# A change to a kernel

A Trainium2 kernel in Tile for eight cores. Each change is traced through the code before it is run; then its result is given, and at the end why.

## The inputs

From the reference program:

~~~python
kernel_name = 'mk_xattn_ffn_d1_seqx_r2_35db0b'
~~~

The reference program's inputs, by name, type and shape, before any split over the cores:

~~~text
x: bfloat16 [8, 1024, 512]
ctx_1024: bfloat16 [8, 64, 512]
L0_xattn_ln_l_w: bfloat16 [512]
L0_xattn_ln_l_b: bfloat16 [512]
L0_xattn_ln_c_w: bfloat16 [512]
L0_xattn_ln_c_b: bfloat16 [512]
L0_xattn_Wq: bfloat16 [512, 1024]
L0_xattn_Wkv: bfloat16 [512, 2048]
L0_xattn_Wo: bfloat16 [1024, 512]
L0_xattn_bo: bfloat16 [512]
L0_ffn_clip_x: bfloat16 [1]
L0_ffn_clip_down: bfloat16 [1]
L0_ffn_w_gate: bfloat16 [1408, 512]
L0_ffn_w_up: bfloat16 [1408, 512]
L0_ffn_w_down: bfloat16 [512, 1408]
~~~

## The kernel

This version passes the check below.

~~~python
from concourse import bass, mybir
from concourse.libnrt import (
    PhysicalAddress,
    get_dma_mask_from_physical,
    logical_to_physical_core_id,
)
F32 = mybir.dt.float32
BF16 = mybir.dt.bfloat16
I16 = mybir.dt.int16
ALU = mybir.AluOpType
ACT = mybir.ActivationFunctionType
AX = mybir.AxisListType
ENG = mybir.EngineType
P = 128
TOK = 1024
NT = TOK // P
DIM = 512
KD = DIM // P
H = 16
D = 64
S = 64
INNER = H * D
FF = 1408
NI = FF // P
EPS = 1e-5
QMAX = 127.0
GROUPS = [list(range(8))]
PW = 4 * KD * P
PD = NI * 64
O_SC = PW + PD
O_SD = O_SC + 8
PAY = O_SD + 2 * 64
def input_shard_spec():
    ax = ("core_a", "core_b", "hbm")
    return {
        "x": (ax, None, None),
        "ctx_1024": (ax, None, None),
        "L0_ffn_w_down": (ax, None),
    }
class Region:
    def __init__(self, pool, at):
        self.pool, self.at = pool, at
    def tile(self, shape, dtype, name):
        n = mybir.dt.size(dtype)
        for d in shape[1:]:
            n *= d
        off = self.at
        self.at += -(-n // 32) * 32
        return self.pool.tile(shape, dtype, name=name, offset=off)
def kernel(tc, ins, outs):
    nc = tc.nc
    out = outs[0]
    x_d = ins["x"][0]
    ctx_d = ins["ctx_1024"][0]
    PSUM = bass.MemoryType.PSUM
    pid_sp = nc.sync.partition_id()
    with (
        tc.tile_pool(name="const", bufs=1) as cp,
        tc.tile_pool(name="small", bufs=2) as sp,
        tc.tile_pool(name="big", bufs=1) as big_pool,
    ):
        lnv = cp.tile([16, P], BF16, name="lnv")
        for n, key in enumerate(("ln_c_w", "ln_c_b", "ln_l_w", "ln_l_b")):
            (nc.sync if n == 0 else nc.scalar).dma_start(
                lnv[4 * n:4 * n + 4, :], ins["L0_xattn_" + key][:].rearrange("(k p) -> k p", p=P)
            )
        clips = cp.tile([1, 2], BF16, name="clips")
        nc.scalar.dma_start(clips[:, 0:1], ins["L0_ffn_clip_x"][:].unsqueeze(0))
        nc.scalar.dma_start(clips[:, 1:2], ins["L0_ffn_clip_down"][:].unsqueeze(0))
        ident = cp.tile([P, P], BF16, name="ident")
        nc.gpsimd.memset(ident[:], 0.0)
        nc.gpsimd.affine_select(
            out=ident[:], in_=ident[:], compare_op=ALU.not_equal, fill=1.0, base=0,
            pattern=[[-1, P]], channel_multiplier=1,
        )
        ones_row = cp.tile([1, P], F32, name="ones_row")
        nc.gpsimd.memset(ones_row[:], 1.0)
        frac = cp.tile([1, P], BF16, name="frac")
        nc.gpsimd.memset(frac[:], 0.5)
        nhalf = cp.tile([P, NT], F32, name="nhalf")
        nc.gpsimd.memset(nhalf[:], -0.5)
        identf = cp.tile([P, P], F32, name="identf")
        ones64 = cp.tile([64, P], F32, name="ones64")
        x2 = cp.tile([P, NT, DIM], F32, name="x2")
        am = cp.tile([P, NT], F32, name="am")
        wall = cp.tile([P, 8, PAY], BF16, name="wall")
        sig = cp.tile([1, 2], F32, name="sig")
        sgr = cp.tile([1, 2, P], F32, name="sgr")
        gx = cp.tile([1, 8], F32, name="gx")
        gh = cp.tile([1, 8], F32, name="gh")
        dummy = cp.tile([1, 2], F32, name="dummy")
        big = big_pool
        pa = Region(big, 16 * 1024)
        with (
            tc.tile_pool(name="wk", bufs=2) as wk,
            tc.tile_pool(name="psA", bufs=2, space=PSUM) as ps,
        ):
            def ps_sc(shape, dtype):
                return ps.tile(shape, dtype, name="sc", tag="sc", bufs=4)
            def ps_et(shape, dtype):
                return ps.tile(shape, dtype, name="et", tag="et", bufs=2)
            def ps_av(shape, dtype):
                return ps.tile(shape, dtype, name="av", tag="av", bufs=2)
            ctx = pa.tile([S, DIM], BF16, name="ctx")
            nc.sync.dma_start(ctx[:], ctx_d)
            x = pa.tile([P, NT, DIM], BF16, name="x")
            xr = x_d.rearrange("(p t) d -> p t d", p=P)
            nc.sync.dma_start(x[:, 0:2, :], xr[:, 0:2, :])
            nc.sync.dma_start(x[:, 2:4, :], xr[:, 2:4, :])
            wkv_d = ins["L0_xattn_Wkv"][:, :].rearrange("(k p) n -> p k n", p=P)
            wq_d = ins["L0_xattn_Wq"][:, :].rearrange("(k p) n -> p k n", p=P)
            wq = big_pool.tile([P, KD, INNER], BF16, name="wq", offset=0)
            wk_s = big_pool.tile([P, KD, INNER], BF16, name="wk_s", offset=8 * 1024)
            nc.sync.dma_start(wk_s[:], wkv_d[:, :, 0:INNER])
            nc.sync.dma_start(wq[:], wq_d)
            nc.sync.dma_start(x[:, 4:8, :], xr[:, 4:8, :])
            w4 = pa.tile([P, 4, DIM], BF16, name="w4")
            t1 = 8 + pid_sp * 3 // 8
            for n, key in enumerate(("L0_ffn_w_gate", "L0_ffn_w_up")):
                wd = ins[key]
                nc.sync.dma_start(w4[:, 2 * n, :], wd[bass.ds(pid_sp * P, P), :])
                nc.sync.dma_start(w4[:, 2 * n + 1, :], wd[bass.ds(t1 * P, P), :])
            wdn = pa.tile([64, FF], BF16, name="wdn")
            nc.sync.dma_start(wdn[:], ins["L0_ffn_w_down"][:, :])
            wv_s = pa.tile([P, KD, INNER], BF16, name="wv_s")
            nc.sync.dma_start(wv_s[:], wkv_d[:, :, INNER:2 * INNER])
            bo = pa.tile([1, DIM], BF16, name="bo")
            nc.sync.dma_start(bo[:], ins["L0_xattn_bo"][:].unsqueeze(0))
            wo = pa.tile([P, 8, DIM], BF16, name="wo")
            nc.sync.dma_start(wo[:], ins["L0_xattn_Wo"][:, :].rearrange("(k p) n -> p k n", p=P))
            warm = pa.tile([P, DIM], BF16, name="warm")
            nc.vector.memset(warm[:], 0.0)
            def keep_warm(n):
                pw = ps_av([P, DIM], F32)
                for _ in range(n):
                    nc.tensor.matmul(pw[:], warm[:, 0:P], warm[:], start=True, stop=True)
            kb = pa.tile([P, 8, P], BF16, name="kb")
            vb = pa.tile([P, 8, P], BF16, name="vb")
            nc.gpsimd.memset(kb[:], 0.0)
            nc.gpsimd.tensor_copy(identf[:], ident[:])
            nc.gpsimd.memset(ones64[:], 1.0)
            nc.gpsimd.memset(vb[:], 0.0)
            latT = pa.tile([P, KD, TOK], BF16, name="latT")
            lat = pa.tile([P, NT, DIM], BF16, name="lat")
            mv = pa.tile([P, NT, 2], F32, name="mv")
            rs = pa.tile([P, NT], F32, name="rs")
            lnp = pa.tile([P, 16], F32, name="lnp")
            ctxT = pa.tile([P, KD, S], BF16, name="ctxT")
            wqT = pa.tile([P, 8, DIM], BF16, name="wqT")
            a_s = pa.tile([P, KD, S * H], BF16, name="a_s")
            b_s = pa.tile([P, 8, DIM], BF16, name="b_s")
            pay = pa.tile([P, PAY], BF16, name="pay")
            payf = pay[:].bitcast(F32)
            es, scs, eTs = {}, {}, {}
            stats, pavs = {}, {}
            def lat_stats(t0, n):
                for t in range(t0, t0 + n):
                    st = sp.tile([P, 6], F32, name="st_x")
                    nc.vector.bn_stats(st[:], x[:, t, :])
                    nc.vector.bn_aggr(mv[:, t, :], st[:])
                sl = slice(t0, t0 + n)
                nc.vector.tensor_scalar(rs[:, sl], mv[:, sl, 1], 1.0 + EPS, EPS * EPS, ALU.mult, ALU.add)
                nc.gpsimd.tensor_tensor(rs[:, sl], rs[:, sl], nhalf[:, sl], ALU.pow)
            def lat_norm(t0, n):
                for t in range(t0, t0 + n):
                    nc.vector.tensor_scalar(
                        lat[:, t, :], x[:, t, :], mv[:, t, 0:1], rs[:, t:t + 1], ALU.subtract, ALU.mult
                    )
            def lat_trans(t0, n):
                per = 1024 // (n * P)
                for k0 in range(0, KD, per):
                    pt = ps_et([P, per, n * P], BF16)
                    for kk in range(per):
                        for tt in range(n):
                            nc.tensor.transpose(
                                pt[:, kk, tt * P:(tt + 1) * P], lat[:, t0 + tt, (k0 + kk) * P:(k0 + kk + 1) * P],
                                ident[:],
                            )
                    for kk in range(per):
                        k = k0 + kk
                        nc.scalar.activation(
                            latT[:, k, t0 * P:(t0 + n) * P], pt[:, kk, :], ACT.Identity,
                            scale=lnp[:, 8 + k:9 + k], bias=lnp[:, 12 + k:13 + k],
                        )
            def kv_blocks(dst, wsrc, scl):
                pk = ps_sc([P, 8, S], F32)
                for m in range(8):
                    for k in range(KD):
                        nc.tensor.matmul(
                            pk[:, m, :], wsrc[:, k, m * P:(m + 1) * P], ctxT[:, k, :],
                            start=(k == 0), stop=(k == KD - 1),
                        )
                d4 = dst[:].rearrange("p m (s b) -> p m s b", b=2)
                nc.vector.tensor_scalar(d4[0:64, :, :, 0], pk[0:64], scl, None, ALU.mult)
                nc.scalar.mul(d4[64:128, :, :, 1], pk[64:128], scl)
            def make_v():
                kv_blocks(vb, wv_s, 1.0)
            def make_b():
                for m in range(8):
                    pq = (ps_av if m % 2 == 0 else ps_et)([P, DIM], F32)
                    nc.tensor.matmul(pq[:], vb[:, m, :], wo[:, m, :], start=True, stop=(m > 0))
                    if m == 0:
                        nc.tensor.matmul(pq[:], frac[:], bo[:], start=False, stop=True)
                    nc.scalar.copy(b_s[:, m, :], pq[:])
            def scores(g):
                t0, n = groups[g]
                scs[g] = []
                for j in range(n):
                    t = t0 + j
                    hfs = [ps_sc([P, 512], F32) for _ in range(2)]
                    scs[g].append(hfs)
                    for k in range(KD):
                        for hf in range(2):
                            nc.tensor.matmul(
                                hfs[hf][:], latT[:, k, t * P:(t + 1) * P],
                                a_s[:, k, 512 * hf:512 * hf + 512],
                                start=(k == 0), stop=(k == KD - 1),
                            )
            def copy_scores(g):
                es[g] = wk.tile([P, 1, S * H], BF16, name="e", bufs=6)
                nc.scalar.copy(es[g][:, 0, 0:512], scs[g][0][0][:])
            def clip_scores(g):
                yield lambda: nc.vector.tensor_scalar(
                    es[g][:, 0, 512:1024], scs.pop(g)[0][1][:], 11.0, -11.0, ALU.min, ALU.max
                )
            def views(g):
                q = 8 * groups[g][1]
                ef = es[g][:, 0:groups[g][1], :].rearrange("p g c -> p (g c)")
                return q, ef, ef.rearrange("p (m s b) -> p m s b", m=q, b=2)
            def sub_max(g):
                q, ef, e4 = views(g)
                mx_t = wk.tile([P, 8, 32, 2], BF16, name="mx")
                mx = mx_t[:, 0:q]
                tt = nc.vector.tensor_tensor
                yield lambda: nc.vector.tensor_scalar(
                    ef[:, 0:512], ef[:, 0:512], 11.0, -11.0, ALU.min, ALU.max
                )
                yield lambda: tt(mx, e4[:, :, 0:32, :], e4[:, :, 32:64, :], ALU.max)
                for w in (16, 8, 4, 2, 1):
                    yield lambda: tt(mx[:, :, 0:w, :], mx[:, :, 0:w, :], mx[:, :, w:2 * w, :], ALU.max)
                yield lambda: tt(e4, e4, mx[:, :, 0:1, :].to_broadcast([P, q, S, 2]), ALU.subtract)
            def exponent(g):
                q, ef, e4 = views(g)
                nc.scalar.activation(ef, ef, ACT.Exp)
            def normalize(g):
                q, ef, e4 = views(g)
                tt = nc.vector.tensor_tensor
                sm_t = wk.tile([P, 8, 32, 2], BF16, name="sm")
                sm = sm_t[:, 0:q]
                sf_t = wk.tile([P, 8, 8, 2], F32, name="sf")
                sf = sf_t[:, 0:q]
                ri = wk.tile([P, 8, 1, 2], F32, name="ri")
                rib = wk.tile([P, 8, 1, 2], BF16, name="rib")
                yield lambda: tt(sm, e4[:, :, 0:32, :], e4[:, :, 32:64, :], ALU.add)
                yield lambda: tt(sm[:, :, 0:16, :], sm[:, :, 0:16, :], sm[:, :, 16:32, :], ALU.add)
                yield lambda: tt(sf, sm[:, :, 0:8, :], sm[:, :, 8:16, :], ALU.add)
                for w in (4, 2, 1):
                    yield lambda: tt(sf[:, :, 0:w, :], sf[:, :, 0:w, :], sf[:, :, w:2 * w, :], ALU.add)
                yield lambda: nc.vector.reciprocal(ri[:, 0:q], sf[:, :, 0:1, :])
                yield lambda: nc.vector.tensor_copy(rib[:, 0:q], ri[:, 0:q])
                yield lambda: tt(e4, e4, rib[:, 0:q].to_broadcast([P, q, S, 2]), ALU.mult)
            def in_turn(*lists):
                lists = list(lists)
                while lists:
                    for li in list(lists):
                        op = next(li, None)
                        if op is None:
                            lists.remove(li)
                        else:
                            op()
            def flip(g):
                t0, n = groups[g]
                e = es.pop(g)
                eTs[g] = []
                for j in range(n):
                    pet = ps_et([P, 8, P], BF16)
                    for m in range(8):
                        nc.tensor.transpose(pet[:, m, :], e[:, j, m * P:(m + 1) * P], ident[:])
                    eT = wk.tile([P, 8, P], BF16, name="eT", bufs=3)
                    nc.scalar.copy(eT[:], pet[:])
                    eTs[g].append(eT)
            def attend(g):
                t0, n = groups[g]
                for j in range(n):
                    t = t0 + j
                    pav = ps_av([P, DIM], F32)
                    nc.tensor.matmul(pav[:], ident[:], x[:, t, :], start=True, stop=False)
                    for m in range(8):
                        nc.tensor.matmul(pav[:], eTs[g][j][:, m, :], b_s[:, m, :], start=False, stop=(m == 7))
                    pavs[t] = pav
            sq = pa.tile([P, DIM], BF16, name="sq")
            nm = pa.tile([P, NT], F32, name="nm")
            ss = pa.tile([P, NT], F32, name="ss")
            nmr = pa.tile([P, NT], F32, name="nmr")
            def copy_x2(t):
                nc.scalar.activation(x2[:, t, :], pavs.pop(t)[:], ACT.Identity, accum_out=nm[:, t:t + 1])
                nc.gpsimd.tensor_scalar(nm[:, t:t + 1], nm[:, t:t + 1], -1.0 / DIM, None, ALU.mult)
            def ln_stats(t):
                c = slice(t, t + 1)
                nc.scalar.activation(sq[:], x2[:, t, :], ACT.Square, bias=nm[:, c], accum_out=ss[:, c])
                nc.gpsimd.tensor_scalar(ss[:, c], ss[:, c], 1.0 / DIM, EPS, ALU.mult, ALU.add)
                nc.gpsimd.tensor_tensor(ss[:, c], ss[:, c], nhalf[:, c], ALU.pow)
                nc.gpsimd.tensor_tensor(nmr[:, c], nm[:, c], ss[:, c], ALU.mult)
            def ln_norm(t):
                nc.scalar.activation(
                    xn[:, t, :], x2[:, t, :], ACT.Identity, scale=ss[:, t:t + 1], bias=nmr[:, t:t + 1]
                )
            def ln_max(g):
                t0, n = groups[g]
                nc.vector.tensor_reduce(
                    am[:, t0:t0 + n], xn[:, t0:t0 + n, :], AX.X, ALU.max, apply_absolute_value=True
                )
            groups = [(t, 1) for t in range(NT)]
            NG = len(groups)
            with tc.manual_schedule(engines={ENG.PE, ENG.Activation, ENG.DVE}):
                nc.scalar.activation(sig[:], clips[:], ACT.Sigmoid)
                nc.scalar.activation(dummy[:], ones_row[:, 0:2], ACT.Exp)
                keep_warm(9)
                st = sp.tile([S, 6], F32, name="st_c")
                nc.vector.bn_stats(st[:], ctx[:])
                mvc = sp.tile([S, 2], F32, name="mvc")
                nc.vector.bn_aggr(mvc[:], st[:])
                rc = sp.tile([S, 1], F32, name="rc")
                nc.vector.tensor_scalar(rc[:], mvc[:, 1:2], EPS, None, ALU.add)
                nc.gpsimd.tensor_tensor(rc[:], rc[:], nhalf[0:S, 0:1], ALU.pow)
                lat_stats(0, 2)
                pt = ps_et([P, 16], BF16)
                nc.tensor.transpose(pt[:], lnv[:], ident[0:16, 0:16])
                nc.vector.tensor_copy(lnp[:], pt[:])
                cn = pa.tile([S, DIM], BF16, name="cn")
                nc.vector.tensor_scalar(cn[:], ctx[:], mvc[:, 0:1], rc[:], ALU.subtract, ALU.mult)
                pt = ps_et([P, KD, S], BF16)
                for k in range(KD):
                    nc.tensor.transpose(pt[:, k, :], cn[:, k * P:(k + 1) * P], ident[0:S, 0:S])
                lat_norm(0, 2)
                for k in range(KD):
                    nc.vector.tensor_scalar(
                        ctxT[:, k, :], pt[:, k, :], lnp[:, k:k + 1], lnp[:, 4 + k:5 + k], ALU.mult, ALU.add
                    )
                lat_trans(0, 2)
                lat_stats(2, 2)
                keep_warm(3)
                kv_blocks(kb, wk_s, D ** -0.5)
                lat_norm(2, 2)
                keep_warm(4)
                for g in range(4):
                    pt = ps_et([P, 2, KD, P], BF16)
                    for mm in range(2):
                        for k in range(KD):
                            m = 2 * g + mm
                            nc.tensor.transpose(pt[:, mm, k, :], wq[:, k, m * P:(m + 1) * P], ident[:])
                    o = wqT[:, 2 * g:2 * g + 2, :].rearrange("p m c -> p (m c)")
                    i_ = pt[:].rearrange("p m k c -> p (m k c)")
                    if g % 2 == 0:
                        nc.vector.tensor_copy(o, i_)
                    else:
                        nc.scalar.copy(o, i_)
                for g in range(2):
                    for k in range(KD):
                        pq = ps_sc([P, 4, P], F32)
                        for mm in range(4):
                            m = 4 * g + mm
                            nc.tensor.matmul(
                                pq[:, mm, :], wqT[:, m, k * P:(k + 1) * P], kb[:, m, :], start=True, stop=True
                            )
                        o = a_s[:, k, 512 * g:512 * g + 512]
                        i_ = pq[:].rearrange("p a c -> p (a c)")
                        if k % 2 == 0:
                            nc.vector.tensor_copy(o, i_)
                        else:
                            nc.scalar.copy(o, i_)
                wam = pa.tile([P, 4], F32, name="wam")
                wsc = payf[:, O_SC // 2:O_SC // 2 + 4]
                winv = pa.tile([P, 4], F32, name="winv")
                wi = pa.tile([P, 4, DIM], I16, name="wi")
                dam = pa.tile([64, 1], F32, name="dam")
                dsc = pa.tile([64, 1], F32, name="dsc")
                dinv = pa.tile([64, 1], F32, name="dinv")
                di = pa.tile([64, FF], I16, name="di")
                ddg = pa.tile([64, 64], F32, name="ddg")
                def weights_scale():
                    nc.vector.tensor_reduce(wam[:], w4[:], AX.X, ALU.max, apply_absolute_value=True)
                    nc.vector.tensor_reduce(dam[:], wdn[:], AX.X, ALU.max, apply_absolute_value=True)
                    nc.vector.tensor_scalar(wsc, wam[:], 1.0 / QMAX, None, ALU.mult)
                    nc.vector.tensor_scalar(dsc[:], dam[:], 1.0 / QMAX, None, ALU.mult)
                    nc.vector.reciprocal(winv[:], wsc)
                    nc.vector.reciprocal(dinv[:], dsc[:])
                    nc.vector.tensor_scalar(ddg[:], identf[0:64, 0:64], dsc[:], None, ALU.mult)
                    for j in range(4):
                        nc.gpsimd.tensor_scalar(wi[:, j, :], w4[:, j, :], winv[:, j:j + 1], None, ALU.mult)
                    nc.gpsimd.tensor_scalar(di[:], wdn[:], dinv[:], None, ALU.mult)
                def weights_clip():
                    nc.vector.tensor_scalar(w4[:], wi[:], QMAX, -QMAX - 1.0, ALU.min, ALU.max)
                    nc.vector.tensor_scalar(wdn[:], di[:], QMAX, -QMAX - 1.0, ALU.min, ALU.max)
                def weights_flip(g):
                    pt = ps_et([P, 2, KD, P], BF16)
                    for jj in range(2):
                        for k in range(KD):
                            nc.tensor.transpose(pt[:, jj, k, :], w4[:, 2 * g + jj, k * P:(k + 1) * P], ident[:])
                    nc.scalar.copy(
                        pay[:, 2 * g * DIM:(2 * g + 2) * DIM], pt[:].rearrange("p j k c -> p (j k c)")
                    )
                def weights_send():
                    pt = ps_et([P, NI, 64], BF16)
                    for c in range(NI):
                        nc.tensor.transpose(pt[:, c, :], wdn[:, c * P:(c + 1) * P], ident[0:64, 0:64])
                    nc.scalar.copy(pay[:, PW:PW + PD], pt[:].rearrange("p i c -> p (i c)"))
                    pq = ps_av([P, 64], F32)
                    nc.tensor.matmul(pq[:], ones64[:], ddg[:], start=True, stop=True)
                    nc.scalar.copy(payf[:, O_SD // 2:O_SD // 2 + 64], pq[:])
                    with tc.collective(replica_groups=GROUPS, shared_outs=[wall[:]], sems=1) as cc:
                        (recv,) = cc.sems
                        inc = cc.remote_dma_broadcast_einops(
                            wall[:], pay[:], remote_sem=recv, repeat="R p f -> S p R f"
                        )
                        cc.wait_inc(recv, inc, acquire=[wall[:]])
                xn = big_pool.tile([P, NT, DIM], F32, name="xn", offset=0)
                none = iter(())
                scores(0)
                copy_scores(0)
                lat_stats(4, 2)
                in_turn(clip_scores(0))
                scores(1)
                lat_trans(2, 2)
                copy_scores(1)
                in_turn(sub_max(0), clip_scores(1))
                scores(2)
                lat_stats(6, 2)
                for i in range(NT + 7):
                    on = lambda t: 0 <= t < NT
                    if on(i + 2):
                        copy_scores(i + 2)
                    in_turn(
                        normalize(i - 1) if on(i - 1) else none,
                        sub_max(i + 1) if on(i + 1) else none,
                        clip_scores(i + 2) if on(i + 2) else none,
                    )
                    if on(i):
                        exponent(i)
                    if i == 0:
                        lat_norm(4, 4)
                        weights_scale()
                    if i == 2:
                        weights_clip()
                    if on(i - 2):
                        flip(i - 2)
                    if on(i - 3):
                        copy_x2(i - 3)
                    if on(i - 4):
                        ln_stats(i - 4)
                    if on(i - 5):
                        ln_norm(i - 5)
                    if on(i + 3):
                        scores(i + 3)
                    if i == 0:
                        make_v()
                        lat_trans(4, 2)
                    if i == 1:
                        make_b()
                        lat_trans(6, 2)
                    if on(i - 2):
                        attend(i - 2)
                    if i in (3, 4):
                        weights_flip(i - 3)
                    if i == 4:
                        weights_send()
                    if on(i - 6):
                        ln_max(i - 6)
                for w_ in range(2):
                    nc.vector.tensor_scalar(
                        sgr[:, w_, :], ones_row[:], sig[:, w_:w_ + 1], 1.0 / QMAX, ALU.mult, ALU.mult
                    )
                nc.scalar.activation(dummy[:], ones_row[:, 0:2], ACT.Silu)
        def global_scale(vec, gbuf, which, pst):
            v1 = sp.tile([P, 1], F32, name="v1")
            nc.vector.tensor_reduce(v1[:], vec, AX.X, ALU.max)
            ptr = pst.tile([1, P], F32, name="ptr", tag="pt")
            nc.tensor.transpose(ptr[:], v1[:], identf[:])
            lm = cp.tile([1, 1], F32, name=f"lm{which}")
            nc.vector.tensor_reduce(lm[:], ptr[:], AX.X, ALU.max)
            with tc.collective(replica_groups=GROUPS, shared_outs=[gbuf[:]], sems=1) as cc:
                (recv,) = cc.sems
                inc = cc.remote_dma_broadcast_einops(gbuf[:], lm[:], remote_sem=recv, repeat="R p c -> S p (R c)")
                cc.wait_inc(recv, inc, acquire=[gbuf[:]])
            pb = pst.tile([P, 8], F32, name="pb", tag="pt")
            nc.tensor.matmul(pb[:], sgr[:, which, :], gbuf[:], start=True, stop=True)
            sb = cp.tile([P, 2], F32, name=f"sb{which}")
            nc.vector.tensor_reduce(sb[:, 0:1], pb[:], AX.X, ALU.max)
            nc.vector.reciprocal(sb[:, 1:2], sb[:, 0:1])
            return sb
        wallf = wall[:].rearrange("p r f -> p (r f)").bitcast(F32).rearrange("p (r f) -> p r f", r=8)
        recv_buf = None
        with (
            tc.tile_pool(name="wk2", bufs=2) as wk2,
            tc.tile_pool(name="ps_t2", bufs=2, space=PSUM) as ps_t2,
            tc.tile_pool(name="ps_g", bufs=3, space=PSUM) as ps_g,
        ):
            pb_ = Region(big_pool, 56 * 1024)
            sx = global_scale(am[:], gx, 0, ps_t2)
            xqT = big_pool.tile([P, KD, TOK], BF16, name="xqT", offset=16 * 1024)
            for t in range(NT):
                qi = wk2.tile([P, DIM], I16, name="qi")
                nc.vector.tensor_scalar(qi[:], xn[:, t, :], sx[:, 1:2], None, ALU.mult)
                qb = wk2.tile([P, DIM], BF16, name="qb")
                nc.vector.tensor_scalar(qb[:], qi[:], QMAX, -QMAX - 1.0, ALU.min, ALU.max)
                pt = ps_t2.tile([P, KD, P], BF16, name="pt", tag="pt")
                for k in range(KD):
                    nc.tensor.transpose(pt[:, k, :], qb[:, k * P:(k + 1) * P], ident[:])
                nc.scalar.copy(xqT[:, :, t * P:(t + 1) * P], pt[:])
            wsx = pb_.tile([P, 8, 4], F32, name="wsx")
            nc.vector.tensor_scalar(
                wsx[:], wallf[:, :, O_SC // 2:O_SC // 2 + 4], sx[:, 0:1], None, ALU.mult
            )
            def slot(i):
                return (i, 0) if i < 8 else (3 * (i - 8), 1)
            hb = pb_.tile([P, NI, TOK], BF16, name="hb")
            hm = pb_.tile([P, NI, 2], F32, name="hm")
            for hf in range(2):
                tok = slice(512 * hf, 512 * hf + 512)
                for i in range(NI):
                    r, e_ = slot(i)
                    pg = ps_g.tile([P, 512], F32, name="pg")
                    pu = ps_g.tile([P, 512], F32, name="pu")
                    for dst, base in ((pg, e_), (pu, 2 + e_)):
                        for k in range(KD):
                            o = base * DIM + k * P
                            nc.tensor.matmul(
                                dst[:], wall[:, r, o:o + P], xqT[:, k, tok], start=(k == 0), stop=(k == KD - 1)
                            )
                    sl = wk2.tile([P, 512], F32, name="sl")
                    nc.scalar.activation(sl[:], pg[:], ACT.Silu, scale=wsx[:, r, e_:e_ + 1])
                    nc.vector.scalar_tensor_tensor(
                        hb[:, i, tok], pu[:], wsx[:, r, 2 + e_:3 + e_], sl[:], ALU.mult, ALU.mult
                    )
                    nc.vector.tensor_reduce(
                        hm[:, i, hf:hf + 1], hb[:, i, tok], AX.X, ALU.max, apply_absolute_value=True
                    )
            sh = global_scale(hm[:].rearrange("p i h -> p (i h)"), gh, 1, ps_t2)
            sdh = pb_.tile([P, 8, 64], F32, name="sdh")
            ob = pb_.tile([P, NT, DIM], BF16, name="ob")
            hq = pb_.tile([P, NI, TOK], BF16, name="hq")
            outr = out.rearrange("b (p t) d -> p b t d", p=P)
            recv_buf = big_pool.tile([P, NT, 7, DIM], BF16, name="recv_buf", offset=0)
            his, pds = {}, {}
            def h_round(t, engine, i0, i1):
                if i0 == 0:
                    his[t] = wk2.tile([P, NI, P], I16, name="hi", bufs=3)
                o, i_ = his[t][:, i0:i1, :], hb[:, i0:i1, t * P:(t + 1) * P]
                if engine is nc.scalar:
                    nc.scalar.activation(o, i_, ACT.Copy, scale=sh[:, 1:2])
                else:
                    nc.vector.tensor_scalar(o, i_, sh[:, 1:2], None, ALU.mult)
            def h_clip(t, i0, i1):
                nc.vector.tensor_scalar(
                    hq[:, i0:i1, t * P:(t + 1) * P], his[t][:, i0:i1, :], QMAX, -QMAX - 1.0, ALU.min, ALU.max
                )
            def down(t):
                pds[t] = pd = ps_g.tile([P, DIM], F32, name="pd", tag="pg")
                for i in range(NI):
                    nc.tensor.matmul(
                        pd[:], hq[:, i, t * P:(t + 1) * P], wall[:, :, PW + i * 64:PW + (i + 1) * 64],
                        start=(i == 0), stop=(i == NI - 1),
                    )
            def finish_tile(t):
                tmp = wk2.tile([P, DIM], F32, name="tmp")
                nc.vector.tensor_tensor(tmp[:], pds.pop(t)[:], sdh[:].rearrange("p r c -> p (r c)"), ALU.mult)
                nc.vector.tensor_tensor(ob[:, t, :], tmp[:], x2[:, t, :], ALU.add)
            with tc.manual_schedule(engines={ENG.PE, ENG.Activation, ENG.DVE}):
                h_round(0, nc.scalar, 0, 5)
                h_round(0, nc.vector, 5, NI)
                h_clip(0, 0, 5)
                h_clip(0, 5, NI)
                nc.vector.tensor_scalar(
                    sdh[:], wallf[:, :, O_SD // 2:O_SD // 2 + 64], sh[:, 0:1], None, ALU.mult
                )
                h_round(1, nc.scalar, 0, NI)
                h_clip(1, 0, NI)
                h_round(2, nc.scalar, 0, NI)
                for t in range(NT):
                    down(t)
                    if t + 2 < NT:
                        h_clip(t + 2, 0, NI)
                    if t + 3 < NT:
                        h_round(t + 3, nc.scalar, 0, NI)
                    finish_tile(t)
                    nc.scalar.dma_start(outr[:, 0, t, :], ob[:, t, :])
            with tc.collective(replica_groups=GROUPS, shared_outs=[recv_buf[:]], sems=NT) as cc:
                for arm in tc.SwitchCoreId([ENG.Pool, ENG.SP], n=128):
                    rank = arm.logical % 8
                    base = arm.logical - rank
                    phys = [logical_to_physical_core_id(base + r, arm.node_id_4) for r in range(8)]
                    masks = [get_dma_mask_from_physical(int(arm) % 128 if r == rank else phys[r], phys[0]) for r in range(8)]
                    if rank == 0:
                        cc.wait_entry_barrier(synchronizes=[recv_buf[:]])
                        for t in range(NT):
                            n = sum(bin(masks[r]).count("1") for r in range(1, 8))
                            cc.wait_inc(cc.sems[t], n, acquire=[recv_buf[:, t, :, :]])
                            nc.sync.dma_start(outr[:, 1:8, t, :], recv_buf[:, t, :, :])
                    else:
                        pa0 = PhysicalAddress.from_phys(phys[0], node_id=arm.node_id_4)
                        for t in range(NT):
                            cc.remote_dma(
                                recv_buf[:, t, rank - 1, :], ob[:, t, :], remote_sem=cc.sems[t],
                                pid=pa0.pnc, routing_id=pa0.rid, dma_engine_mask=masks[rank],
                            )
~~~

## The check

Each version is built for the chip and then run in the instruction-level simulator with its race detector on. The run must end, and the outputs must be finite and agree with the reference within bounds. A version can fail by a data race, a semaphore race, a deadlock, NaN or inf, wrong values, a read of memory that it has not written, or a refusal by the build. The simulator fills memory that was never written with NaN and refuses most reads of bytes that still belong to an earlier tile. Tile gives a tile its slot at its first write; tiles of one tag take their slots in the order in which the code first writes them, while other ready work may be reordered; a deadlock over slots is found when the kernel is built. The race detector takes semaphore waits and drains, with what follows from them, as order. Queue order serves between TensorE's matmuls and transposes, except in the row-tile case below; on another engine it does not order a compute instruction's write after an earlier compute instruction's read, whatever the distance. It also counts as data races, when nothing orders them, two engines on one PSUM bank and 32-partition quadrant, reads included; two matmuls from different row tiles of one tiling mode into one bank and quadrant; and two Pool instructions in which different Q7 cores both read or both write the same 16 partitions, the cores being counted from each operand's start partition. A wait on an engine's compute instruction covers its earlier compute instructions. Most reads of SBUF or PSUM bytes last written under another tensor's name are refused, padding included.

## Change 1, to the kernel above

~~~diff
--- before.py
+++ after.py
@@ -130,8 +130,8 @@
             nc.sync.dma_start(wo[:], ins["L0_xattn_Wo"][:, :].rearrange("(k p) n -> p k n", p=P))
             warm = pa.tile([P, DIM], BF16, name="warm")
             nc.vector.memset(warm[:], 0.0)
-            def keep_warm(n):
-                pw = ps_av([P, DIM], F32)
+            def keep_warm(n, ps_=None):
+                pw = (ps_ or ps_av)([P, DIM], F32)
                 for _ in range(n):
                     nc.tensor.matmul(pw[:], warm[:, 0:P], warm[:], start=True, stop=True)
             kb = pa.tile([P, 8, P], BF16, name="kb")
@@ -161,9 +161,9 @@
                 sl = slice(t0, t0 + n)
                 nc.vector.tensor_scalar(rs[:, sl], mv[:, sl, 1], 1.0 + EPS, EPS * EPS, ALU.mult, ALU.add)
                 nc.gpsimd.tensor_tensor(rs[:, sl], rs[:, sl], nhalf[:, sl], ALU.pow)
-            def lat_norm(t0, n):
+            def lat_norm(t0, n, engine=nc.vector):
                 for t in range(t0, t0 + n):
-                    nc.vector.tensor_scalar(
+                    engine.tensor_scalar(
                         lat[:, t, :], x[:, t, :], mv[:, t, 0:1], rs[:, t:t + 1], ALU.subtract, ALU.mult
                     )
             def lat_trans(t0, n):
@@ -191,7 +191,10 @@
                             start=(k == 0), stop=(k == KD - 1),
                         )
                 d4 = dst[:].rearrange("p m (s b) -> p m s b", b=2)
-                nc.vector.tensor_scalar(d4[0:64, :, :, 0], pk[0:64], scl, None, ALU.mult)
+                if dst is vb:
+                    nc.scalar.mul(d4[0:64, :, :, 0], pk[0:64], scl)
+                else:
+                    nc.vector.tensor_scalar(d4[0:64, :, :, 0], pk[0:64], scl, None, ALU.mult)
                 nc.scalar.mul(d4[64:128, :, :, 1], pk[64:128], scl)
             def make_v():
                 kv_blocks(vb, wv_s, 1.0)
@@ -205,6 +208,7 @@
             def scores(g):
                 t0, n = groups[g]
                 scs[g] = []
+                es[g] = wk.tile([P, 1, S * H], BF16, name="e", bufs=6)
                 for j in range(n):
                     t = t0 + j
                     hfs = [ps_sc([P, 512], F32) for _ in range(2)]
@@ -217,11 +221,10 @@
                                 start=(k == 0), stop=(k == KD - 1),
                             )
             def copy_scores(g):
-                es[g] = wk.tile([P, 1, S * H], BF16, name="e", bufs=6)
                 nc.scalar.copy(es[g][:, 0, 0:512], scs[g][0][0][:])
             def clip_scores(g):
                 yield lambda: nc.vector.tensor_scalar(
-                    es[g][:, 0, 512:1024], scs.pop(g)[0][1][:], 11.0, -11.0, ALU.min, ALU.max
+                    es[g][:, 0, 512:1024], scs[g][0][1][:], 11.0, -11.0, ALU.min, ALU.max
                 )
             def views(g):
                 q = 8 * groups[g][1]
@@ -269,16 +272,18 @@
                         else:
                             op()
             def flip(g):
-                t0, n = groups[g]
                 e = es.pop(g)
-                eTs[g] = []
-                for j in range(n):
-                    pet = ps_et([P, 8, P], BF16)
-                    for m in range(8):
-                        nc.tensor.transpose(pet[:, m, :], e[:, j, m * P:(m + 1) * P], ident[:])
-                    eT = wk.tile([P, 8, P], BF16, name="eT", bufs=3)
+                pet = ps_et([P, 8, P], BF16)
+                for m in range(8):
+                    nc.tensor.transpose(pet[:, m, :], e[:, 0, m * P:(m + 1) * P], ident[:])
+                eT = wk.tile([P, 8, P], BF16, name="eT", bufs=3)
+                if g < NT - 1:
                     nc.scalar.copy(eT[:], pet[:])
-                    eTs[g].append(eT)
+                else:
+                    nc.scalar.copy(eT[:, 0:4, :], pet[:, 0:4, :])
+                    nc.vector.tensor_copy(eT[:, 4:8, :], pet[:, 4:8, :])
+                    keep_warm(6, ps_sc)
+                eTs[g] = [eT]
             def attend(g):
                 t0, n = groups[g]
                 for j in range(n):
@@ -292,24 +297,41 @@
             nm = pa.tile([P, NT], F32, name="nm")
             ss = pa.tile([P, NT], F32, name="ss")
             nmr = pa.tile([P, NT], F32, name="nmr")
+            RD = DIM ** -0.5
             def copy_x2(t):
-                nc.scalar.activation(x2[:, t, :], pavs.pop(t)[:], ACT.Identity, accum_out=nm[:, t:t + 1])
-                nc.gpsimd.tensor_scalar(nm[:, t:t + 1], nm[:, t:t + 1], -1.0 / DIM, None, ALU.mult)
+                c = slice(t, t + 1)
+                if t in BN:
+                    st = sp.tile([P, 6], F32, name="st_2")
+                    nc.vector.bn_stats(st[:], pavs[t][:])
+                    nc.vector.bn_aggr(mv[:, t, :], st[:])
+                    nc.scalar.copy(x2[:, t, :], pavs[t][:])
+                    nc.gpsimd.tensor_scalar(ss[:, c], mv[:, t, 1:2], EPS, -0.5, ALU.add, ALU.pow)
+                else:
+                    nc.scalar.activation(x2[:, t, :], pavs.pop(t)[:], ACT.Identity, accum_out=nm[:, c])
+                    nc.gpsimd.tensor_scalar(nm[:, c], nm[:, c], -RD / DIM, None, ALU.mult)
             def ln_stats(t):
                 c = slice(t, t + 1)
-                nc.scalar.activation(sq[:], x2[:, t, :], ACT.Square, bias=nm[:, c], accum_out=ss[:, c])
-                nc.gpsimd.tensor_scalar(ss[:, c], ss[:, c], 1.0 / DIM, EPS, ALU.mult, ALU.add)
-                nc.gpsimd.tensor_tensor(ss[:, c], ss[:, c], nhalf[:, c], ALU.pow)
-                nc.gpsimd.tensor_tensor(nmr[:, c], nm[:, c], ss[:, c], ALU.mult)
+                if t not in BN:
+                    nc.scalar.activation(
+                        sq[:], x2[:, t, :], ACT.Square, scale=RD, bias=nm[:, c], accum_out=ss[:, c]
+                    )
+                    nc.gpsimd.tensor_scalar(ss[:, c], ss[:, c], EPS, -0.5, ALU.add, ALU.pow)
+                    nc.gpsimd.tensor_scalar(nmr[:, c], nm[:, c], 1.0 / RD, ss[:, c], ALU.mult, ALU.mult)
             def ln_norm(t):
-                nc.scalar.activation(
-                    xn[:, t, :], x2[:, t, :], ACT.Identity, scale=ss[:, t:t + 1], bias=nmr[:, t:t + 1]
+                c = slice(t, t + 1)
+                if t in BN:
+                    nc.vector.tensor_scalar(
+                        xn[:, t, :], pavs.pop(t)[:], mv[:, t, 0:1], ss[:, c], ALU.subtract, ALU.mult
+                    )
+                elif t < 5:
+                    nc.gpsimd.tensor_scalar(xn[:, t, :], x2[:, t, :], ss[:, c], nmr[:, c], ALU.mult, ALU.add)
+                else:
+                    nc.scalar.activation(xn[:, t, :], x2[:, t, :], ACT.Identity, scale=ss[:, c], bias=nmr[:, c])
+            def ln_max(t):
+                nc.vector.tensor_reduce(
+                    am[:, t:t + 1], xn[:, t, :], AX.X, ALU.max, apply_absolute_value=True
                 )
-            def ln_max(g):
-                t0, n = groups[g]
-                nc.vector.tensor_reduce(
-                    am[:, t0:t0 + n], xn[:, t0:t0 + n, :], AX.X, ALU.max, apply_absolute_value=True
-                )
+            BN = (6, 7)
             groups = [(t, 1) for t in range(NT)]
             NG = len(groups)
             with tc.manual_schedule(engines={ENG.PE, ENG.Activation, ENG.DVE}):
@@ -374,13 +396,23 @@
                 winv = pa.tile([P, 4], F32, name="winv")
                 wi = pa.tile([P, 4, DIM], I16, name="wi")
                 dam = pa.tile([64, 1], F32, name="dam")
+                dam2 = pa.tile([64, 2], F32, name="dam2")
                 dsc = pa.tile([64, 1], F32, name="dsc")
                 dinv = pa.tile([64, 1], F32, name="dinv")
                 di = pa.tile([64, FF], I16, name="di")
                 ddg = pa.tile([64, 64], F32, name="ddg")
+                def weights_absmax():
+                    for j in range(4):
+                        yield lambda: nc.vector.tensor_reduce(
+                            wam[:, j:j + 1], w4[:, j, :], AX.X, ALU.max, apply_absolute_value=True
+                        )
+                        if j % 2 == 1:
+                            h_ = slice(j // 2 * (FF // 2), (j // 2 + 1) * (FF // 2))
+                            yield lambda: nc.vector.tensor_reduce(
+                                dam2[:, j // 2:j // 2 + 1], wdn[:, h_], AX.X, ALU.max, apply_absolute_value=True
+                            )
                 def weights_scale():
-                    nc.vector.tensor_reduce(wam[:], w4[:], AX.X, ALU.max, apply_absolute_value=True)
-                    nc.vector.tensor_reduce(dam[:], wdn[:], AX.X, ALU.max, apply_absolute_value=True)
+                    nc.vector.tensor_tensor(dam[:], dam2[:, 0:1], dam2[:, 1:2], ALU.max)
                     nc.vector.tensor_scalar(wsc, wam[:], 1.0 / QMAX, None, ALU.mult)
                     nc.vector.tensor_scalar(dsc[:], dam[:], 1.0 / QMAX, None, ALU.mult)
                     nc.vector.reciprocal(winv[:], wsc)
@@ -416,44 +448,49 @@
                         cc.wait_inc(recv, inc, acquire=[wall[:]])
                 xn = big_pool.tile([P, NT, DIM], F32, name="xn", offset=0)
                 none = iter(())
+                wmax = weights_absmax()
                 scores(0)
                 copy_scores(0)
                 lat_stats(4, 2)
+                lat_norm(4, 2, nc.gpsimd)
                 in_turn(clip_scores(0))
+                lat_trans(2, 2)
                 scores(1)
-                lat_trans(2, 2)
                 copy_scores(1)
-                in_turn(sub_max(0), clip_scores(1))
+                in_turn(sub_max(0))
+                in_turn(clip_scores(1))
                 scores(2)
                 lat_stats(6, 2)
+                lat_norm(6, 2, nc.gpsimd)
                 for i in range(NT + 7):
                     on = lambda t: 0 <= t < NT
-                    if on(i + 2):
-                        copy_scores(i + 2)
                     in_turn(
                         normalize(i - 1) if on(i - 1) else none,
                         sub_max(i + 1) if on(i + 1) else none,
                         clip_scores(i + 2) if on(i + 2) else none,
+                        wmax if i == 0 else none,
                     )
                     if on(i):
                         exponent(i)
                     if i == 0:
-                        lat_norm(4, 4)
                         weights_scale()
-                    if i == 2:
+                    if i == 3:
                         weights_clip()
                     if on(i - 2):
                         flip(i - 2)
+                    if on(i + 2):
+                        copy_scores(i + 2)
                     if on(i - 3):
                         copy_x2(i - 3)
                     if on(i - 4):
                         ln_stats(i - 4)
                     if on(i - 5):
                         ln_norm(i - 5)
+                    if i == 0:
+                        make_v()
                     if on(i + 3):
                         scores(i + 3)
                     if i == 0:
-                        make_v()
                         lat_trans(4, 2)
                     if i == 1:
                         make_b()
~~~

### Trace

1. The hunks, in order.
   - `keep_warm(n, ps_=None)`: the PSUM tag can be chosen.
   - `lat_norm(..., engine)`: the engine can be Pool.
   - `kv_blocks`: for `vb`, rows 0:64 of `pk` are read by ACT.
   - `scores`: calls `wk.tile` for `es[g]`. `clip_scores` no longer pops `scs`.
   - `flip`: tile 7's evacuation is split between ACT and DVE, and six warm matmuls go to tag "sc".
   - `copy_x2`, `ln_stats`, `ln_norm`, `ln_max`: tiles 6 and 7 use `bn_stats`; tiles 0 to 4 are normalised on Pool; the others use a scaled Square.
   - `dam2` and `weights_absmax` replace two reductions.
   - Main loop: `lat_trans(2, 2)`, `lat_norm`, `copy_scores`, `make_v` and `weights_clip` move.

2. Names and closures. `BN` is assigned after the functions but before any call. In `weights_absmax` the lambdas capture `j` and `h_` late. `in_turn` calls `op()` right after `next(li, None)`, before the generator advances, so `j` is still 0, 1, 2, 3. The order is wam0, wam1, dam2[0] with `h_` 0:704, wam2, wam3, dam2[1] with 704:1408. All six run at i=0 because `in_turn` empties every list. `weights_scale` then reads `dam2[:, 0:1]` and `dam2[:, 1:2]`, both written under that name.

3. Tag "e", bufs=6. The `tile()` call moved, but the slot is taken at the first write. The first writes are copy(0), copy(1), then clip(2), clip(3) and so on, in ascending g. Tile g lives from iteration g-2 to flip(g) at g+2, so five are live. Does `sub_max` read an unwritten half? `sub_max(i + 1)` runs at i, while clip(i+1) and copy(i+1) were issued at i-1. Both halves have been written.

4. Tag "sc", four banks, with PE, ACT and DVE in program order.
   - scores(0) takes A0, A1; scores(1) takes A2, A3; scores(2) reuses A0, A1 after copy(0) and clip(0).
   - At i=0, `make_v` takes `pk` from scores(1)'s bank, freed by copy(1) and clip(1), both issued earlier.
   - scores(3) then needs the other bank of scores(1) and whichever bank of scores(2) is freed first. The latter waits for copy(2), which stands in ACT order after exponent(0) and before the `pk` reads. exponent(0) needs only sub_max(0), issued before the loop.
   - At i=1, scores(4) needs the other of copy(2) and clip(2) and ACT's two `pk` reads, all issued at i=0.
   - At i=2, copy(4) follows flip(0)'s `eT` copy on ACT. flip(0) needs normalize(0), which was on DVE at i=1. No cycle forms.
   - The last `flip`: `keep_warm(6, ps_sc)` at i=9 comes after scores(7) at i=4 and its readers at i=5, so a bank is free. Nothing reads it.

5. Tag "av", two banks, where tiles 6 and 7 now stay longer.
   - attend(6) is at i=8 and needs bank 4, freed by copy_x2(4) at i=7.
   - attend(7) is at i=9 and needs bank 5, freed by copy_x2(5) at i=8.
   - ln_norm(6) at i=11 and ln_norm(7) at i=12 read them last; no later "av" tile is written.
   - At i=4 the `pq` of `weights_send` needs attend(1)'s bank, read by copy_x2(1) earlier in that trip. This closes.

6. PSUM collisions. `copy_x2(6)` has DVE `bn_stats` and ACT `copy` read one bank, and flip(7) has ACT and DVE read one 2 KiB `pet` bank. The Trainium skill's PSUM page counts even read against read as a collision in one bank and quadrant. Here each pair is on one tensor under Tile, whose bank tracker serialises two engines there; `manual_schedule` fixes engine order, and nothing printed drops the dependencies. ACT reads `pet` first and DVE waits. attend(7) depends on both halves of `eT`.

7. Pool operands. `lat_norm` reads `x`, `mv`, `rs` and writes `lat`; `ln_norm` reads `x2`, `ss`, `nmr` and writes `xn`: all SBUF. `copy_x2` on Pool reads `mv`, not `pavs`. Pointer scalars are F32 in each pair. All these accesses start at partition 0, so each Q7 core keeps to its own 16 partitions. Is `tensor_scalar(..., EPS, -0.5, ALU.add, ALU.pow)` legal on Pool? The previous version used pow through `tensor_tensor` with `nhalf`; the Trainium skill does not say whether the immediate form is accepted. This stays a small open risk.

8. Moved reads of `lat` and `mv`. `lat_norm(4, 2)` and `(6, 2)` follow their `lat_stats`. `lat_trans(4, 2)` at i=0 and `lat_trans(6, 2)` at i=1 read afterwards, and scores(4) at i=1 follows the former. `bn_aggr` rewrites `mv[:, 6, :]` at i=9 after Pool read it as a scalar; this write-after-read is tracked, and the data chain lat, latT, scores(6), attend(6) also precedes it. `lat_trans(2, 2)` before scores(1) needs only `lat_norm(2, 2)`.

9. Arithmetic.
   - nm = -RD·sum/512 = -RD·mean.
   - Square gives (RD·x - RD·mean)², which sums to the variance because RD² = 1/512; then EPS is added and the power -0.5 taken.
   - nmr = nm/RD·ss = -mean·rstd, and the Pool form x2·ss + nmr matches the ACT form.
   - For 6 and 7, (pav - mean)·ss with `mv[..., 1]` as variance gives the same value. `x2` for 6 and 7 is still written by ACT for `finish_tile`.

10. `weights_clip` at i=3 comes before `weights_flip(0)` at i=3, `weights_flip(1)` at i=4 and `weights_send` at i=4. `wi` and `di` come from Pool work issued at i=0. In `vb`, ACT writes both interleaved halves after the Pool memset, and `make_b` at i=1 reads them.

11. Space and overlap. `dam2` adds 32 bytes to the region, whose end is near 112,000 bytes; the second phase already reaches 112,864. `st_2` is tiny. `xn` at offset 0 covers `wq` and `wk_s`, last read in the setup before the loop; the first writer is now Pool at i=5, which waits for the release of those tiles as any first writer does.

12. Weighing. No certain fault appears. The riskiest new access is the DVE and ACT sharing of `pavs[6]`, `pavs[7]` and the last `pet`, closed by the same-tensor bank serialisation. The remaining doubt is the pow immediate on Pool. The forecast is a pass.

Verdict before the run: it passes the check (chance of passing: 86 in 100).

### Result

The version was refused by the build.

~~~text
AssertionError: tensor_scalar on nc.gpsimd: op0=add and op1=pow must each be one of bypass, add, subtract, mult, max, min, is_equal, is_gt, is_ge, is_le, is_lt, the Pool engine's TENSOR_SCALAR op set (neuron-cc: NCC_IXCG966 "Instruction engine check failed (Pool)"; a bit-vector op pair is a Vector-engine-only form there, NCC_IBIR766). not_equal and the bit-vector ops run on nc.vector.tensor_scalar; divide, pow, mod and abs_max on neither engine's tensor_scalar
~~~

## Trying a fix

Step 7 named this as an open risk. The message settles it: `op0=add` is in the Pool engine's op set, `op1=pow` is not. Both lines pairing `ALU.add, ALU.pow` need repair, in `copy_x2` and `ln_stats`: Pool adds `EPS`, then `tensor_tensor` raises to `nhalf`, as before the change.

~~~diff
--- before.py
+++ after.py
@@ -306,5 +306,6 @@
                     nc.vector.bn_aggr(mv[:, t, :], st[:])
                     nc.scalar.copy(x2[:, t, :], pavs[t][:])
-                    nc.gpsimd.tensor_scalar(ss[:, c], mv[:, t, 1:2], EPS, -0.5, ALU.add, ALU.pow)
+                    nc.gpsimd.tensor_scalar(ss[:, c], mv[:, t, 1:2], EPS, None, ALU.add)
+                    nc.gpsimd.tensor_tensor(ss[:, c], ss[:, c], nhalf[:, c], ALU.pow)
                 else:
                     nc.scalar.activation(x2[:, t, :], pavs.pop(t)[:], ACT.Identity, accum_out=nm[:, c])
@@ -316,5 +317,6 @@
                         sq[:], x2[:, t, :], ACT.Square, scale=RD, bias=nm[:, c], accum_out=ss[:, c]
                     )
-                    nc.gpsimd.tensor_scalar(ss[:, c], ss[:, c], EPS, -0.5, ALU.add, ALU.pow)
+                    nc.gpsimd.tensor_scalar(ss[:, c], ss[:, c], EPS, None, ALU.add)
+                    nc.gpsimd.tensor_tensor(ss[:, c], ss[:, c], nhalf[:, c], ALU.pow)
                     nc.gpsimd.tensor_scalar(nmr[:, c], nm[:, c], 1.0 / RD, ss[:, c], ALU.mult, ALU.mult)
             def ln_norm(t):
~~~

Both refused forms become an add and a `tensor_tensor` pow, which the kernel already builds on Pool. `nhalf` has eight F32 columns of -0.5, so column t exists and the values stay the same. No memory is added, and all operands start at partition 0. The other new Pool pairs use only subtract, mult and add. What remains is a fault that the refusal hid, such as a slot cycle or a PSUM pairing; the trace found none. Chance of passing: 87 in 100.

The patched version passed the check.

The run confirms that the build accepts the split form and that the values agree; the patched version was not run on a chip. The patch cures the fault for the check. It gives up the fusion of add and pow into one Pool instruction at both places. "as before the change" fits `ln_stats`; the `t in BN` branch of `copy_x2` is new. The run tested both hunks together. No further place to mend shows.

## Why change 1 failed

The deciding rule comes from the build's message alone: each op of the instruction must be in the engine's op set for it, and pow is in neither engine's `tensor_scalar`, so moving the fused call to Vector would not have helped. Before the change `ln_stats` was protected because its `tensor_scalar` carried `ALU.mult, ALU.add` and left the power to a separate instruction against a constant tile.

On a chip. The build refuses this version, so no program exists and nothing reaches a chip.

The trace in hindsight. Step 7 asked the right question and then left it as "a small open risk". Step 12 named it again as the remaining doubt, ranked the shared PSUM reads as riskier, and forecast a pass although nothing shown supported pow in `tensor_scalar`.

The printed kernel gave a hint, though not a proof: each of its pows, for `rs`, `rc` and `ss`, runs as a Pool `tensor_tensor` against the specially filled `nhalf`, even where a `tensor_scalar` with a free second op stands directly before it, as in `nc.vector.tensor_scalar(rc[:], mvc[:, 1:2], EPS, None, ALU.add)`. Step 9 checked the arithmetic of the fused form in `ln_stats` without its legality.

Steps 3, 4, 5 and 6, on the slots and the shared banks, hold and fit the pass of the patched version. Step 1 misdescribes one hunk, without effect on the verdict: it gives the scaled Square to "the others" after tiles 6 and 7 and tiles 0 to 4, but `if t not in BN` gives it to all of tiles 0 to 5.

To carry over. When a change moves an op, such as pow, from one instruction into another, check each op against that instruction's own op set on its engine, since the same op on another instruction of the engine proves nothing. A detour such as a constant tile kept only to feed pow is a sign that the short form may be refused.
